# A change to a kernel

A Trainium2 kernel in Tile for eight cores. Each change is traced through the code before it is run; then its result is given, and at the end why.

## The inputs

From the reference program:

~~~python
kernel_name = 'mk_recurrent_d2_jaxref_r4_41cfc6'
~~~

The reference program's inputs, by name, type and shape, before any split over the cores:

~~~text
L0_attn_x: bfloat16 [4, 1024, 256]
L0_attn_qkv_w: bfloat16 [256, 768]
L0_attn_qkv_b: bfloat16 [768]
L0_attn_proj_w: bfloat16 [256, 256]
L0_attn_proj_b: bfloat16 [256]
L0_attn_rel_bias: bfloat16 [127, 16]
L0_ffn_w_router: bfloat16 [256, 32]
L0_ffn_w_gate: bfloat16 [32, 256, 256]
L0_ffn_w_up: bfloat16 [32, 256, 256]
L0_ffn_w_down: bfloat16 [32, 256, 256]
L1_attn_Wq: bfloat16 [256, 256]
L1_attn_bq: bfloat16 [256]
L1_attn_Wk: bfloat16 [256, 256]
L1_attn_bk: bfloat16 [256]
L1_attn_Wv: bfloat16 [256, 256]
L1_attn_bv: bfloat16 [256]
L1_ffn_Wg: bfloat16 [256, 8]
L1_ffn_bg: bfloat16 [8]
L1_ffn_W1: bfloat16 [8, 256, 1024]
L1_ffn_b1: bfloat16 [8, 1024]
L1_ffn_W2: bfloat16 [8, 1024, 256]
L1_ffn_b2: bfloat16 [8, 256]
~~~

## The kernel

This version passes the check below. Parts that the changes do not touch are left out, as marked.

~~~python
from contextlib import ExitStack
import numpy as np
import ml_dtypes
import concourse.bass as bass
import concourse.tile as tile
from concourse import mybir
F32 = mybir.dt.float32
BF = mybir.dt.bfloat16
U32 = mybir.dt.uint32
AF = mybir.ActivationFunctionType
OP = mybir.AluOpType
AX = mybir.AxisListType
GROUPS = [list(range(8))]
NB = 129
def input_shard_spec():
    ax = ("core_a", "core_b", "hbm")
    return {
        "L0_attn_x": (("core_a", "core_b"), "hbm", None),
        "L0_ffn_w_gate": (ax, None, None),
        "L0_ffn_w_up": (ax, None, None),
        "L0_ffn_w_down": (ax, None, None),
    }
def _consts():
    bf = ml_dtypes.bfloat16
    p = np.arange(128)
    ident = np.eye(128)
    ustrict = (p[:, None] < p[None, :]).astype(np.float64)
    uincl = (p[:, None] <= p[None, :]).astype(np.float64)
    nlow = -(p[:, None] >= p[None, :]).astype(np.float64)
    ones = np.ones((128, 128))
    seg = np.tile((np.arange(128) % 32 != 0)[None, :], (128, 1))
    iorow = np.repeat(np.arange(192)[None, :], 128, 0)
    ca = np.concatenate([ident, ones, iorow], 1).astype(bf)
    seg8 = np.tile((np.arange(64) % 8 != 0)[None, :], (128, 1))
    cb = np.concatenate([ustrict, uincl, nlow, seg, seg8], 1).astype(bf)
    bins = np.array(list(range(1, 128)) + [0, 128])
    e = np.arange(256)
    ang = 2 * np.pi * np.outer(e, bins) / 256
    Fr, Fi = np.cos(ang), -np.sin(ang)
    Fi[:, 127:] = 0
    Fm = np.concatenate([Fr, Fi], 1)
    fwd = Fm.reshape(2, 128, 258).transpose(1, 0, 2)
    wgt = np.where((bins == 0) | (bins == 128), 1.0, 2.0) / 256
    Ir = (np.cos(ang) * wgt).T
    Ii = (-np.sin(ang) * wgt).T[:127]
    inv = np.concatenate([Ir, Ii], 0).reshape(2, 128, 256).transpose(1, 0, 2)
    cf = np.concatenate([fwd.reshape(128, -1), inv.reshape(128, -1)], 1).astype(bf)
    ex = np.arange(32)
    core, e4 = ex // 4, ex % 4
    iota32 = np.tile(1.0 * ex, (128, 1))
    B1 = np.tile(1024.0 * e4 + 128 * core, (128, 1))
    B2 = np.tile(4096.0 + 32 * e4 - 128 - 1024 * e4, (128, 1))
    coef = np.tile(128.0 - 32 * np.arange(4), (128, 1))
    col = np.tile(np.arange(32.0), (128, 1))
    pp = p[:, None].astype(np.float64)
    mh = np.tile(np.array([-0.5] * 4 + [0.5, -1.0, 0, 0]), (128, 1))
    hmask = np.zeros((128, 8))
    for h in range(8):
        hmask[16 * h : 16 * h + 16, h] = 1
    cval = np.tile((np.arange(8) // 2)[None, :], (128, 1))
    cs = np.concatenate([iota32, B1, B2, coef, col, pp, mh, hmask, cval, pp + 1], 1).astype(np.float32)
    pc = np.zeros((8, 128, 24), np.float32)
    for r in range(8):
        pc[r, :, 0:4] = 4 * r + np.arange(4)
        pc[r, :, 4:12] = np.arange(8) < r
        pc[r, :, 12:20] = (np.arange(8) == r - 1) * (r % 2)
    hsel = np.zeros((16, 16, 64))
    for h in range(16):
        hsel[h, h] = 1
    hsel = hsel.reshape(16, 1024).astype(bf)
    return ca, cb, cf, cs, pc, hsel
class _InOrder:
    def __init__(self, tc, engine):
        self._tc, self._engine = tc, engine
    def __getattr__(self, name):
        fn = getattr(self._engine, name)
        return lambda *a, **k: self._tc.keep_in_program_order(fn(*a, **k))
def kernel(tc, ins, outs):
    nc = tc.nc
    V, S, G, PE = (_InOrder(tc, e) for e in (nc.vector, nc.scalar, nc.gpsimd, nc.tensor))
    SP = nc.sync
    out = outs[0]
    ca_np, cb_np, cf_np, cs_np, pc_np, hsel_np = _consts()
    ca_d = nc.inline_tensor(ca_np, name="ca")
    cb_d = nc.inline_tensor(cb_np, name="cb")
    cf_d = nc.inline_tensor(cf_np, name="cf")
    cs_d = nc.inline_tensor(cs_np, name="cs")
    pc_d = nc.inline_tensor(pc_np, name="pc")
    it_d = nc.inline_tensor(np.repeat(np.arange(1, 513, dtype=np.int16)[None, :], 128, 0), name="it512")
    x2_d = nc.dram_tensor("x2_d", [4, 128, 256], BF)
    hsel_d = nc.inline_tensor(hsel_np, name="hsel")
    y_all = nc.dram_tensor("y_all", [5, 8, 128, 256], BF)
    x_all = nc.dram_tensor("x_all", [128, 8, 1024], BF)
    with (
        tc.sbuf_pool(name="sb", bufs=1) as sb,
        tc.sbuf_pool(name="wk", bufs=2) as wk,
        tc.psum_pool(name="pg", bufs=4) as pg,
        ExitStack() as l0ps,
    ):
        pb = l0ps.enter_context(tc.psum_pool(name="pb", bufs=2))
        def T(name, shape, dt=F32, tag=None):
            return sb.tile(shape, dt, name=name, tag=tag or name)
        def P1(shape=(128, 512), dt=F32):
            return pg.tile(list(shape), dt, name="pg1", tag="pg1")
        def P2(shape=(128, 1024), dt=F32):
            return pb.tile(list(shape), dt, name="pb1", tag="pb1")
        def AG(dst, src, pattern, stream, sizes=None):
            with tc.collective(replica_groups=GROUPS, shared_outs=[dst], sems=1, stream=stream) as cc:
                (recv,) = cc.sems
                inc = cc.remote_dma_broadcast_einops(dst, src, remote_sem=recv, repeat=pattern)
                cc.wait_inc(recv, inc, acquire=[dst])
        x_sb = T("x_sb", [128, 4, 256], BF)
        wr = T("wr", [128, 2, 32], BF)
        ca = T("ca", [128, 448], BF)
        cb = T("cb", [128, 576], BF)
        cs = T("cs", [128, cs_np.shape[1]])
        pc = T("pc", [128, 24])
        xin = ins["L0_attn_x"][:, :, :].rearrange("b (c p) d -> p (b c) d", p=128)
        SP.dma_start(out=x_sb[:], in_=xin)
        nc.scalar.dma_start(out=ca[:], in_=ca_d[:, :])
        SP.dma_start(out=wr[:], in_=ins["L0_ffn_w_router"][:, :].rearrange("(k p) e -> p k e", p=128))
        nc.scalar.dma_start(out=cs[:], in_=cs_d[:, :])
        wqkv = T("wqkv", [128, 2, 768], BF)
        nc.scalar.dma_start(out=wqkv[:], in_=ins["L0_attn_qkv_w"][:, :].rearrange("(k p) e -> p k e", p=128))
        bq6 = T("bq6", [6, 128], BF)
        pid = SP.partition_id()
        SP.dma_start(out=pc[:], in_=pc_d[bass.ds(pid, 1), :, :].rearrange("o p k -> p (o k)"))
        SP.dma_start(out=cb[:], in_=cb_d[:, :])
        SP.dma_start(out=bq6[:], in_=ins["L0_attn_qkv_b"][:].rearrange("(m p) -> m p", p=128))
        relT = T("relT", [64, 64, 16], BF)
        rb = ins["L0_attn_rel_bias"][:, :]
        SP.dma_start(out=relT[:].rearrange("q j h -> q (j h)"), in_=bass.AP(rb.tensor, rb.offset, [[16, 64], [1, 1024]]))
        hsel = T("hsel", [16, 1024], BF)
        SP.dma_start(out=hsel[:], in_=hsel_d[:, :])
        def hold(inst, after, why):
            tc.add_manual_dep(
                inst.ins, after.ins.name, mybir.DependencyInfo(mybir.DependencyClass.Sync, mybir.DependencyReason.DATA), reason=why
            )
        wg = T("wg", [128, 4, 2, 256], BF)
        wu = T("wu", [128, 4, 2, 256], BF)
        wd = T("wd", [128, 4, 2, 256], BF)
        wp = T("wp", [128, 2, 256], BF)
        bp = T("bp", [1, 256], BF)
        cf = T("cf", [128, cf_np.shape[1]], BF)
        fwd = cf[:, 0:516].rearrange("p (k n) -> p k n", k=2)
        inv = cf[:, 516:1028].rearrange("p (k n) -> p k n", k=2)
        whr = T("whr", [128, 3, 2, 256], BF)
        bhr = T("bhr", [3, 256], BF)
        wg1 = T("wg1", [128, 2, 8], BF)
        bg1 = T("bg1", [1, 8], BF)
        b1r = T("b1r", [64, 128], BF)
        b2r = T("b2r", [8, 256], BF)
        it512 = T("it512", [128, 512], mybir.dt.int16)
        W1 = T("W1", [128, 8, 2, 1024], BF)
        W2 = T("W2", [128, 8, 8, 256], BF)
        def load_l0(after, which):
            for t, n in which:
                if n in ("gate", "up", "down"):
                    i = SP.dma_start(out=t[:].rearrange("p e k f -> p (e k) f"), in_=ins["L0_ffn_w_" + n][:, :, :].rearrange("e (k p) f -> p (e k) f", p=128))
                elif n == "w":
                    i = SP.dma_start(out=t[:], in_=ins["L0_attn_proj_w"][:, :].rearrange("(k p) e -> p k e", p=128))
                else:
                    i = SP.dma_start(out=t[:], in_=ins["L0_attn_proj_b"][:].unsqueeze(0))
                hold(i, after, "behind the routing exchange")
        def load_one(chain, o, i):
            d = SP.dma_start(out=o, in_=i)
            hold(d, chain[-2], "two loads in flight")
            chain.append(d)
        def load_l1(after):
            chain = [after, after]
            ld = lambda o, i: load_one(chain, o, i)
            ld(cf[:], cf_d[:, :])
            for i, n in enumerate("qkv"):
                ld(whr[:, i], ins["L1_attn_W" + n][:, :].rearrange("(k p) d -> p k d", p=128))
                ld(bhr[i : i + 1, :], ins["L1_attn_b" + n][:].unsqueeze(0))
            ld(wg1[:], ins["L1_ffn_Wg"][:, :].rearrange("(k p) e -> p k e", p=128))
            ld(bg1[:], ins["L1_ffn_bg"][:].unsqueeze(0))
            ld(b1r[:], ins["L1_ffn_b1"][:, :].rearrange("e (t p) -> (e t) p", p=128))
            ld(b2r[:], ins["L1_ffn_b2"][:, :])
            ld(it512[:], it_d[:, :])
            load_w(chain[-1], (0,))
        def load_w(after, es):
            chain = [after, after]
            ld = lambda o, i: load_one(chain, o, i)
            for e in es:
                ld(W1[:, e], ins["L1_ffn_W1"][e].rearrange("(k p) f -> p k f", p=128))
                ld(W2[:, e], ins["L1_ffn_W2"][e].rearrange("(t p) d -> p t d", p=128))
        ident, ones, iorow, io192 = ca[:, 0:128], ca[:, 128:256], ca[:, 256:384], ca[:, 256:448]
        ustr, uinc, nlow, seg = (cb[:, 128 * i : 128 * i + 128] for i in range(4))
        iota32, B1, B2 = cs[:, 0:32], cs[:, 32:64], cs[:, 64:96]
        coef, colv, pv = cs[:, 96:100], cs[:, 100:132], cs[:, 132:133]
        mh, hmask = cs[:, 133:141], cs[:, 141:149]
        cval, p1v, seg8 = cs[:, 149:157], cs[:, 157:158], cb[:, 512:576]
        myexp, prior, carsel = pc[:, 0:4], pc[:, 4:12], pc[:, 12:20]
        mm, tp = PE.matmul, PE.transpose
        vB = T("vB", [128, 8, 8, 2, 17], BF)
        G.memset(vB[:], 0.0)
        for h2 in range(2):
            G.memset(vB[64 * h2 : 64 * h2 + 64, :, :, h2, 16], 1.0)
        exc = T("exc", [128, 5, 32], BF)
        G.memset(exc[:, 0, :], 0.0)
        bias = T("bias", [64, 16, 64], BF)
        G.tensor_copy(out=bias[:], in_=relT[:, ::-1, :].rearrange("q j h -> q h j"))
        i2 = T("i2", [64, 2, 64], BF)
        for w in range(2):
            G.tensor_copy(out=i2[:, w, :], in_=ident[0:64, 0:64])
        def transpose_all(src, nm, tag=None):
            dst = T(nm, [128, 2, 512], BF, tag=tag)
            for k in range(2):
                pt = P1((128, 1024), BF)
                for c in range(4):
                    tp(out=pt[:, c * 128 : c * 128 + 128], in_=src[:, c, k * 128 : k * 128 + 128], identity=ident)
                (S.copy if k else V.tensor_copy)(out=dst[:, k, :], in_=pt[:, 0:512])
            return dst
        junk = T("junk", [128, 512], BF)
        V.memset(junk[:], 0.0)
# ... lines 217 to 219 left out
        def spin(n):
            jt = P1()
            for _ in range(n):
                mm(jt[:], junk[:, 0:128], junk[:], start=True, stop=True)
        spin(3)
        S.activation(out=warm[:], in_=one512[:, 0:1], func=AF.Sqrt)
# ... lines 226 to 246 left out
        def fill_iox(q):
            S.copy(out=iox[:, :, 8 * q : 8 * q + 8], in_=iorow.unsqueeze(2).to_broadcast([128, 128, 8]))
# ... lines 249 to 269 left out
        spin(3)
        with tc.collective(replica_groups=GROUPS, shared_outs=[ev[:]], sems=1, stream="idx") as cc:
            (recv,) = cc.sems
            inc = cc.remote_dma_broadcast_einops(ev[:], pay[:], remote_sem=recv, repeat="R p f -> S p R f")
            S.activation(out=rs1[:], in_=rs1[:], func=AF.Sqrt)
            fill_iox(1)
# ... lines 276 to 287 left out
            for c in range(4):
                G.tensor_tensor(out=exc[:, c + 1, :], in0=exc[:, c, :], in1=oh[:, c, :], op=OP.add)
            cc.wait_inc(recv, inc, acquire=[ev[:]])
        with tc.collective(replica_groups=GROUPS, shared_outs=[x_all[:, :, :]], sems=1, stream="xall") as cc:
            (recv,) = cc.sems
            inc = cc.remote_dma_broadcast_einops(x_all[:, :, :], xn[:].rearrange("p c d -> p (c d)"), remote_sem=recv, repeat="R p f -> S p R f")
            bcol = T("bcol", [128, 6])
            pt = P1((128, 1024), BF)
# ... lines 296 to 305 left out
            def qk(m, o):
                pp_ = P1()
                cc_ = slice(o + m * 128, o + m * 128 + 128)
                for k in range(2):
                    mm(pp_[:], wqkv[:, k, cc_], xnT[:, k, :], start=(k == 0), stop=(k == 1))
                if o == 0:
                    S.activation(out=qT[:, m, :], in_=pp_[:], func=AF.Identity, scale=0.25, bias=bcol[:, m : m + 1])
                else:
                    S.activation(out=kT[:, m, :], in_=pp_[:], func=AF.Identity, bias=bcol[:, 2 + m : 3 + m])
            def kmask(engine, m, hs):
                ks = kT[:, m, :].rearrange("p (w k) -> p w k", w=8)
                for h in hs:
                    if engine is S:
                        S.activation(out=kM[:, m, :, h, :], in_=ks, func=AF.Copy, scale=hmask[:, h : h + 1])
                    else:
                        engine.tensor_scalar(kM[:, m, :, h, :], ks, hmask[:, h : h + 1], None, OP.mult)
# ... lines 322 to 324 left out
            MB = T("MB", [128, 2, 4, 32], BF)
            M = T("M", E3, BF)
# ... lines 327 to 346 left out
            RH = T("RH", [128, 2, 2, 4, 32], BF)
# ... lines 348 to 393 left out
            S.activation(out=warm[:], in_=one512[:, 0:1], func=AF.Exp)
            cc.wait_inc(recv, inc, acquire=[x_all[:, :, :]])
        xg = T("xg", [128, 5, 256], BF)
        xrows = x_all[:, :, :].rearrange("p r (c d) -> (p r c) d", c=4)
        gats = []
        for t in (4, 0, 1, 2, 3):
            gat = G.indirect_dma_start(
                out=xg[:, t, :], out_offset=None, in_=xrows, in_offset=bass.IndirectOffsetOnAxis(ap=idx[:, t : t + 1], axis=0)
            )
            gats.append(gat)
        load_l0(gats[0], ((wd, "down"), (wp, "w"), (bp, "b")))
        ecnt = T("ecnt", [128, 8, 32])
# ... lines 406 to 408 left out
        def v_proj(wq):
            pp_ = P1()
            for w in range(4):
                ww = 4 * wq + w
                for h2 in range(2):
                    o_ = pp_[64 * h2 : 64 * h2 + 64, w * 128 : w * 128 + 128]
                    for k in range(2):
                        mm(o_, xnT[:, k, 64 * ww : 64 * ww + 64], wv4[:, k, h2], start=(k == 0), stop=(k == 1))
            for h2 in range(2):
                ps = slice(64 * h2, 64 * h2 + 64)
                S.copy(out=vB[ps, 4 * wq : 4 * wq + 4, :, h2, 0:16], in_=pp_[ps, :].rearrange("p (w a d) -> p w a d", w=4, a=8))
# ... lines 420 to 424 left out
        def a_scores(pr):
# ... lines 426 to 439 left out
            smx = wk.tile([128, 16], BF, name="smx", tag="smx")
# ... lines 441 to 443 left out
        def a_max(pr):
            sp, smx = at[pr]["sp"], at[pr]["smx"]
            ptm = P1((128, 1024), BF)
            tp(out=ptm[0:16, 0:128], in_=smx[:], identity=ident)
            mT = wk.tile([16, 128], BF, name="mT", tag="mT")
            V.tensor_copy(out=mT[:], in_=ptm[0:16, 0:128])
            at[pr]["mT"] = mT
        def a_exp(pr):
            sp, mT = at[pr]["sp"], at[pr]["mT"]
            for m in range(2):
                mm(sp[:, 512 * m : 512 * m + 512], mT[:], hsel[:, 512 * m : 512 * m + 512], start=False, stop=True, skip_group_check=True)
            pe_ = wk.tile([128, 1024], BF, name="pe_", tag="pe_")
            S.activation(out=pe_[:], in_=sp[:], func=AF.Exp)
            at[pr]["pe"] = pe_
        def a_tr(pr):
            pe_ = at[pr]["pe"]
            pt = P1((128, 1024), BF)
            for hp in range(8):
                tp(out=pt[:, hp * 128 : hp * 128 + 128], in_=pe_[:, hp * 128 : hp * 128 + 128], identity=ident)
            pT = wk.tile([128, 1024], BF, name="pT", tag="pT")
            V.tensor_copy(out=pT[:], in_=pt[:])
            at[pr]["pT"] = pT
        def a_av(pr):
# ... lines 467 to 479 left out
            rc = wk.tile([128, 16], F32, name="rc", tag="rc")
# ... lines 481 to 487 left out
        def a_aoT(pr):
            pt2 = P1((128, 1024), BF)
            for k in range(2):
                tp(out=pt2[:, k * 128 : k * 128 + 128], in_=aob[:, pr, k * 128 : k * 128 + 128], identity=ident)
            S.copy(out=aoT[:, :, pr * 128 : pr * 128 + 128], in_=pt2[:, 0:256].rearrange("p (k n) -> p k n", k=2))
        def a_out(pr):
            pp_ = P1()
            for k in range(2):
                mm(pp_[:, 0:256], aoT[:, k, pr * 128 : pr * 128 + 128], wp[:, k, :], start=(k == 0), stop=False)
            mm(pp_[:, 0:256], one512[:, 0:128], bpp[:], start=False, stop=True)
            S.mul(out=sO[:, pr, :], in_=pp_[:, 0:256], mul=0.5)
        WF = T("WF", [128, 3, 2, 258], BF)
        bF = T("bF", [1, 3, 258], BF)
        bhT = T("bhT", [128, 2, 3], BF)
        def wfreq(i):
            for m in range(2):
                pp_ = P1()
                for k in range(2):
                    mm(pp_[:, 0:258], whr[:, i, k, m * 128 : m * 128 + 128], fwd[:, k, :], start=(k == 0), stop=(k == 1))
                S.copy(out=WF[:, i, m, :], in_=pp_[:, 0:258])
            pp_ = P1()
            for k in range(2):
                mm(pp_[0:1, 0:258], bhT[:, k, i : i + 1], fwd[:, k, :], start=(k == 0), stop=(k == 1))
            S.copy(out=bF[:, i, :], in_=pp_[0:1, 0:258])
# ... lines 512 to 514 left out
        def x_tr(t):
            pt = P1((128, 1024), BF)
            for k in range(2):
                tp(out=pt[:, k * 128 : k * 128 + 128], in_=xg[:, t, k * 128 : k * 128 + 128], identity=ident)
            if t == 4:
                V.tensor_copy(out=xgT[:, :, :, 128:160], in_=pt[:, 0:256].rearrange("p (k e n) -> p k e n", k=2, e=4))
            else:
                V.tensor_copy(out=xgT[:, :, t, 0:128], in_=pt[:, 0:256].rearrange("p (k n) -> p k n", k=2))
        def f_up(e):
            for f in range(2):
                gu2 = P1()
                gp, up = gu2[:, 0:160], gu2[:, 160:320]
                for w, pp_ in ((wg, gp), (wu, up)):
                    for k in range(2):
                        mm(pp_, w[:, e, k, f * 128 : f * 128 + 128], xgT[:, k, e, :], start=(k == 0), stop=(k == 1))
                th = wk.tile([128, 160], F32, name="th", tag="th")
                S.activation(out=th[:], in_=gp, func=AF.Tanh, scale=0.5)
                gu = wk.tile([128, 160], F32, name="gu", tag="gu")
                V.scalar_tensor_tensor(out=gu[:], in0=th[:], scalar=1.0, in1=gp, op0=OP.add, op1=OP.mult)
                V.scalar_tensor_tensor(out=hx[:, e, f, :], in0=gu[:], scalar=0.5, in1=up, op0=OP.mult, op1=OP.mult)
        def f_down(e):
            yp = P1()
            for f in range(2):
                mm(yp[:, 0:256], hx[:, e, f, 0:128], wd[:, e, f, :], start=(f == 0), stop=(f == 1))
            S.copy(out=y_sb[:, e, :], in_=yp[:, 0:256])
# ... lines 540 to 602 left out
        ydst = [y_all[t, :, :, :] for t in range(5)]
        with tc.collective(replica_groups=GROUPS, shared_outs=ydst, sems=1, stream="y") as cc:
            (recv,) = cc.sems
            inc = 0
            for t in range(5):
                inc += cc.remote_dma_broadcast_einops(ydst[t], y_sb[:, t, :], remote_sem=recv, repeat="R p f -> S R p f")
            a_scores(3)
            a_av(0)
# ... lines 611 to 638 left out
            a_out(3)
            cc.wait_inc(recv, inc, acquire=ydst)
        yt = T("yt", [128, 4, 256], BF, tag="relT")
        yrows = y_all[:, :, :, :].rearrange("t r p d -> (t r p) d")
# ... lines 643 to 653 left out
        def x2_a(c):
            r = wk.tile([128, 256], F32, name="r", tag="r")
            V.scalar_tensor_tensor(out=r[:], in0=yt[:, c, :], scalar=ge[:, c : c + 1], in1=xn[:, c, :], op0=OP.mult, op1=OP.add)
            th2 = wk.tile([128, 256], F32, name="th2", tag="th2")
            S.activation(out=th2[:], in_=r[:], func=AF.Tanh, scale=0.5)
            rr[c] = (r, th2)
# ... lines 660 to 674 left out
        def x2_c(c):
            cc_ = slice(c, c + 1)
            V.tensor_scalar(xn2[:, c, :], x2[:, c, :], mv2[:, cc_, 0], rs2[:, cc_], OP.subtract, OP.mult)
            pt = P1((128, 1024), BF)
            for k in range(2):
                tp(out=pt[:, k * 128 : k * 128 + 128], in_=xn2[:, c, k * 128 : k * 128 + 128], identity=ident)
            S.copy(out=x2T[:, :, c * 128 : c * 128 + 128], in_=pt[:, 0:256].rearrange("p (k n) -> p k n", k=2))
# ... lines 682 to 689 left out
        x2_c(1)
        xrow = [SP.dma_start(out=x2_d[0:2, :, :].rearrange("c p d -> p c d"), in_=xn2[:, 0:2, :])]
        x2_b((2, 3))
        wfreq(1)
        x2_c(2)
        x2_c(3)
        xrow.append(SP.dma_start(out=x2_d[2:4, :, :].rearrange("c p d -> p c d"), in_=xn2[:, 2:4, :]))
        wfreq(2)
        glp = P1()
# ... lines 699 to 703 left out
        l0ps.close()
        pa = l0ps.enter_context(tc.psum_pool(name="pa", bufs=1))
        B48 = [128, 4, 8]
        l1 = T("l1", B48)
# ... lines 708 to 716 left out
        S.activation(out=pe1[:], in_=pe1[:], func=AF.Exp)
# ... lines 718 to 751 left out
        def cmul(dst, a, b, conj):
            ta = wk.tile([128, 2, NB], F32, name="ta", tag="th")
            tb = wk.tile([128, 2, NB], F32, name="tb", tag="gu")
            V.tensor_tensor(out=ta[:], in0=a, in1=b, op=OP.mult)
            V.tensor_tensor(out=tb[:, 0, :], in0=a[:, 0, :], in1=b[:, 1, :], op=OP.mult)
            V.tensor_tensor(out=tb[:, 1, :], in0=a[:, 1, :], in1=b[:, 0, :], op=OP.mult)
            V.tensor_tensor(out=dst[:, 0, :], in0=ta[:, 0, :], in1=ta[:, 1, :], op=OP.add if conj else OP.subtract)
            V.tensor_tensor(out=dst[:, 1, :], in0=tb[:, 1, :], in1=tb[:, 0, :], op=OP.subtract if conj else OP.add)
        xk2 = lambda c: xk[:, c].rearrange("p a n -> p (a n)")
        def freq(c, i):
            pp_ = P1()
            for k in range(2):
                mm(pp_[:, 0:258], x2T[:, k, c * 128 : c * 128 + 128], WF[:, i, k, :], start=(k == 0), stop=False)
            mm(pp_[:, 0:258], one512[:, 0:128], bF[:, i, :], start=False, stop=True)
            S.copy(out=f[:, c, i].rearrange("p a n -> p (a n)"), in_=pp_[:, 0:258])
        def power(c):
            sq = wk.tile([128, 3, 2, NB], F32, name="sq", tag="pe_")
            V.tensor_tensor(out=sq[:], in0=f[:, c], in1=f[:, c], op=OP.mult)
            V.tensor_tensor(out=mag[:, c], in0=sq[:, :, 0, :], in1=sq[:, :, 1, :], op=OP.add)
            cmul(raw[:, c], f[:, c, 1], f[:, c, 2], False)
        def units():
            mflat = mag[:].rearrange("p c b n -> p c (b n)")
            S.activation(out=mflat, in_=mflat, func=AF.Sqrt)
            V.tensor_scalar(mflat, mflat, 1e-8, None, OP.add)
            V.tensor_tensor(out=mag[:, :, 1, :], in0=mag[:, :, 1, :], in1=mag[:, :, 2, :], op=OP.mult)
            V.reciprocal(out=mag[:, :, 1, :], in_=mag[:, :, 1, :])
            for c in range(4):
                V.tensor_tensor(out=xk[:, c], in0=raw[:, c], in1=mag[:, c, 1, :].unsqueeze(1).to_broadcast([128, 2, NB]), op=OP.mult)
        def units_q():
            for c in range(4):
                V.reciprocal(out=mag[:, c, 0, :], in_=mag[:, c, 0, :])
# ... lines 783 to 806 left out
        def unbind_a(c):
# ... lines 808 to 814 left out
            o_ = wk.tile([128, 2, NB], BF, name="o_", tag="o_")
            oc = wk.tile([128, 2, NB], F32, name="oc", tag="r")
# ... lines 817 to 819 left out
        def unbind_b(c):
            of = ob[c][:].rearrange("p a n -> p (a n)")
            pt2 = P1((128, 1024), BF)
            for k in range(2):
                tp(out=pt2[:, k * 128 : k * 128 + 128], in_=of[:, k * 128 : k * 128 + 128], identity=ident)
            oT = wk.tile([128, 2, 128], BF, name="oT", tag="oT")
            V.tensor_copy(out=oT[:], in_=pt2[:, 0:256].rearrange("p (k n) -> p k n", k=2))
            ob[c] = oT
        def unbind_c(c):
            oT = ob[c]
            pp_ = P1()
            for k in range(2):
                mm(pp_[:, 0:256], oT[:, k, :], inv[:, k, :], start=(k == 0), stop=(k == 1))
            V.tensor_scalar(s1[:, c, :], pp_[:, 0:256], 0.5, None, OP.mult)
# ... lines 834 to 853 left out
        RJ = lambda j: RH2[:].rearrange("p q e j -> p (q e) j")[:, :, j]
# ... lines 855 to 864 left out
        for h in range(2):
            ps = slice(64 * h, 64 * h + 64)
            ev_ = lambda q: sl[ps, 1, q].rearrange("p (b t) -> p b t", t=2)[:, :, h]
            V.scalar_tensor_tensor(out=tv[ps, 8:12], in0=ev_(0), scalar=128.0, in1=ev_(1), op0=OP.mult, op1=OP.add)
        ix2 = T("ix2", [128, 12], U32)
        V.tensor_scalar(ix2[:], tv[:], -1.0, 0.0, OP.add, OP.max)
        xg2 = T("xg2", [128, 12, 256], BF, tag="iox")
        order = []
        for b in range(4):
            order += [2 * b, 8 + b, 2 * b + 1]
        x2rows = x2_d[:, :, :].rearrange("c p d -> (c p) d")
        for t in order:
            gi = G.indirect_dma_start(
                out=xg2[:, t, :], out_offset=None, in_=x2rows, in_offset=bass.IndirectOffsetOnAxis(ap=ix2[:, t : t + 1], axis=0)
            )
            for x_ in xrow:
                hold(gi, x_, "rows written")
        V.tensor_tensor(out=ws[:, 0:8], in0=sl[:, 0, 2], in1=sl[:, 0, 3], op=OP.add)
        for h in range(2):
            ps = slice(64 * h, 64 * h + 64)
            ev_ = lambda q: sl[ps, 1, q].rearrange("p (b t) -> p b t", t=2)[:, :, h]
            V.tensor_tensor(out=ws[ps, 8:12], in0=ev_(2), in1=ev_(3), op=OP.add)
        PTt = [T("PT0", [128, 4, 512], BF, tag="wu")] + [T("PT%d" % i, [128, 2, 512], BF, tag=g) for i, g in enumerate(("xg", "xgT", "hx", "y_sb"), 1)]
        PT = [PTt[0][:, i] for i in range(4)] + [PTt[1 + i // 2][:, i % 2] for i in range(8)]
        PT = {t: PT[n] for n, t in enumerate(order)}
        def place(t):
            V.tensor_scalar(PT[t], it512[:], tv[:, t : t + 1], None, OP.is_equal)
        freq(1, 2)
        for i in range(3):
            freq(2, i)
        cw = T("cw", B48)
        ok = [T("ok0", B48), T("ok1", B48)]
        for k in range(2):
            V.tensor_tensor(
                out=ok[k][:],
                in0=iota32[:, 0:8].unsqueeze(1).to_broadcast(B48),
                in1=if2[:, :, k : k + 1].to_broadcast(B48),
                op=OP.is_equal,
            )
            V.tensor_tensor(out=ok[k][:], in0=ok[k][:], in1=w12[:, :, k : k + 1].to_broadcast(B48), op=OP.mult)
        V.tensor_tensor(out=cw[:], in0=ok[0][:], in1=ok[1][:], op=OP.add)
        lostk = lost[:].rearrange("p (c k) -> p c k", c=4)
        cwo = T("cwo", B48)
        for k in range(2):
            V.tensor_tensor(out=ok[k][:], in0=ok[k][:], in1=lostk[:, :, k : k + 1].to_broadcast(B48), op=OP.mult)
        V.tensor_tensor(out=cwo[:], in0=ok[0][:], in1=ok[1][:], op=OP.add)
        lsum = T("lsum", [128, 1], BF)
        V.tensor_reduce(out=lsum[:], in_=lost[:], axis=AX.X, op=OP.max)
        nlp = P1()
        mm(nlp[0:1, 0:1], lsum[:], ones[:, 0:1], start=True, stop=True)
        nlost = T("nlost", [1, 1], mybir.dt.int32)
        V.tensor_copy(out=nlost[:], in_=nlp[0:1, 0:1])
        cwb = T("cwb", B48, BF)
        V.tensor_copy(out=cwb[:], in_=cw[:])
        cwT = T("cwT", [8, 512], BF)
        pt = P1((128, 1024), BF)
        for c in range(4):
            tp(out=pt[0:8, c * 128 : c * 128 + 128], in_=cwb[:, c, :], identity=ident)
        S.copy(out=cwT[:], in_=pt[0:8, 0:512])
        acc = pa.tile([128, 1024], F32, name="acc", tag="acc")
        for b in range(2):
            mm(acc[:, 512 * b : 512 * b + 512], junk[:, 0:128], junk[:], start=True, stop=False)
        ac = lambda c: acc[:, 256 * c : 256 * c + 256]
        for c in range(4):
            mm(ac(c), cwT[:, c * 128 : c * 128 + 128], b2r[:], start=False, stop=False)
        x2g = T("x2g", [128, 2, 8, 192], BF, tag="OHs")
        hTs, yb = {}, {}
        def g_tr(t):
            pt = P1((128, 1024), BF)
            for k in range(2):
                tp(out=pt[:, k * 128 : k * 128 + 128], in_=xg2[:, t, k * 128 : k * 128 + 128], identity=ident)
            if t < 8:
                V.tensor_copy(out=x2g[:, :, t, 0:128], in_=pt[:, 0:256].rearrange("p (k n) -> p k n", k=2))
            else:
                e = 2 * (t - 8)
                V.tensor_copy(out=x2g[:, :, e : e + 2, 128:192], in_=pt[:, 0:256].rearrange("p (k e n) -> p k e n", k=2, e=2))
        def up(e):
            hTs[e] = T("hT", [128, 8, 192], BF, tag=("wqkv", "whr")[e % 2])
            for q in range(4):
                pp_ = P1()
                for f2 in range(2):
                    ft = 2 * q + f2
                    for k in range(2):
                        mm(pp_[:, 192 * f2 : 192 * f2 + 192], W1[:, e, k, ft * 128 : ft * 128 + 128], x2g[:, k, e, :], start=(k == 0), stop=(k == 1))
                for f2 in range(2):
                    ft = 2 * q + f2
                    S.activation(out=hTs[e][:, ft, :], in_=pp_[:, 192 * f2 : 192 * f2 + 192], func=AF.Gelu_apprx_tanh, bias=b1T[:, e * 8 + ft : e * 8 + ft + 1])
        def evac(t, yp):
            y_ = wk.tile([128, 256], BF, name="y2", tag="y2")
            S.activation(out=y_[:], in_=yp, func=AF.Copy, scale=ws[:, t : t + 1])
            yb[t] = y_
        def down(e):
            yA = py.tile([128, 256], F32, name="yA", tag="yA")
            for ft in range(8):
                mm(yA[:], hTs[e][:, ft, 0:128], W2[:, e, ft, :], start=(ft == 0), stop=(ft == 7))
            evac(e, yA[:])
            if e % 2 == 0:
                yb["B"] = py.tile([128, 256], F32, name="yB", tag="yB")
            h = e % 2
            for ft in range(8):
                mm(yb["B"][64 * h : 64 * h + 64, :], hTs[e][:, ft, 128:192], W2[:, e, ft, :], start=(ft == 0), stop=(ft == 7))
            if h:
                evac(8 + e // 2, yb["B"][:])
        def combine(t, last=False):
            for c in range(4):
                mm(ac(c), PT[t][:, c * 128 : c * 128 + 128], yb[t][:], start=False, stop=False)
        def overflow():
            ET = mybir.EngineType
            n = nc.values_load(nlost[0:1, 0:1], engines=(ET.PE, ET.DVE, ET.Activation), min_val=0, max_val=128)
            with tc.If(n > 0):
                for e in range(8):
                    for c in range(4):
                        hy = T("hO", [128, 10, 128], BF, tag="iox")
                        hO, y_ = hy[:, 0:8], hy[:, 8:10].rearrange("p a n -> p (a n)")
                        for q in range(2):
                            pp_ = P1()
                            for f4 in range(4):
                                for k in range(2):
                                    ft = 4 * q + f4
                                    nc.tensor.matmul(pp_[:, 128 * f4 : 128 * f4 + 128], W1[:, e, k, ft * 128 : ft * 128 + 128], x2T[:, k, c * 128 : c * 128 + 128], start=(k == 0), stop=(k == 1))
                            for f4 in range(4):
                                ft = 4 * q + f4
                                nc.scalar.activation(out=hO[:, ft, :], in_=pp_[:, 128 * f4 : 128 * f4 + 128], func=AF.Gelu_apprx_tanh, bias=b1T[:, e * 8 + ft : e * 8 + ft + 1])
                        yo = P1()
                        for ft in range(8):
                            nc.tensor.matmul(yo[:, 0:256], hO[:, ft, :], W2[:, e, ft, :], start=(ft == 0), stop=(ft == 7))
                        nc.vector.tensor_scalar(y_, yo[:, 0:256], cwo[:, c, e : e + 1], None, OP.mult)
                        nc.tensor.matmul(ac(c), ident, y_, start=False, stop=False)
        py = l0ps.enter_context(tc.psum_pool(name="py", bufs=1))
        power(0)
        for t in order[0:3]:
            g_tr(t)
        power(1)
        for e in range(8):
            up(e)
            if e == 0:
                for i in range(3):
                    freq(3, i)
                for t in order[3:5]:
                    g_tr(t)
                for t in order[0:3]:
                    place(t)
                power(2)
            elif 2 * e + 1 < 8 or e < 7:
                nxt = e + 2
                if nxt < 8:
                    for t in ((nxt, 8 + nxt // 2) if nxt % 2 == 0 else (nxt,)):
                        g_tr(t)
                if e + 1 < 8:
                    for t in ((e + 1, 8 + (e + 1) // 2) if (e + 1) % 2 == 0 else (e + 1,)):
                        if t not in order[0:3]:
                            place(t)
            if e == 1:
                power(3)
            if e == 2:
                units()
            if e > 0:
                down(e - 1)
            if e > 1:
                combine(e - 2)
                if e % 2 and e > 2:
                    combine(8 + (e - 3) // 2)
            if e == 3:
                carry()
                units_q()
            if e == 4:
                unbind_a(0)
            if e == 5:
                unbind_a(1)
                unbind_b(0)
            if e == 6:
                unbind_a(2)
                unbind_b(1)
                unbind_c(0)
                unbind_a(3)
            if e == 7:
                unbind_b(2)
                unbind_c(1)
                overflow()
        unbind_b(3)
        unbind_c(2)
        down(7)
        combine(6)
        unbind_c(3)
        combine(7)
        combine(11)
        for b in range(2):
            mm(acc[:, 512 * b : 512 * b + 512], junk[:, 0:128], junk[:], start=False, stop=True)
        fin = T("fin", [128, 4, 256], BF, tag="xT")
        for c in range(4):
            th3 = wk.tile([128, 256], F32, name="th2", tag="th2")
            S.activation(out=th3[:], in_=ac(c), func=AF.Tanh, scale=0.5)
            r = wk.tile([128, 256], F32, name="r3", tag="r")
            V.scalar_tensor_tensor(out=r[:], in0=th3[:], scalar=1.0, in1=ac(c), op0=OP.add, op1=OP.mult)
            V.tensor_tensor(out=r[:], in0=r[:], in1=s1[:, c, :], op=OP.mult)
            V.tensor_tensor(out=fin[:, c, :], in0=r[:], in1=x2[:, c, :], op=OP.add)
        oall = T("oall", [128, 4, 8, 256], BF, tag="kM")
        o4 = out[:, :, :].rearrange("b s d -> (b s) d").rearrange("(r c p) d -> c p r d", r=8, p=128)
        odst = [oall[:, c] for c in range(4)]
        with tc.collective(replica_groups=GROUPS, shared_outs=odst, sems=4, stream="out") as cc:
            incs = []
            for c in range(4):
                incs.append(cc.remote_dma_broadcast_einops(odst[c], fin[:, c, :], remote_sem=cc.sems[c], repeat="R p f -> S p R f"))
            for c in range(4):
                cc.wait_inc(cc.sems[c], incs[c], acquire=[odst[c]])
        for c in range(4):
            SP.dma_start(out=o4[c], in_=oall[:, c])
~~~

## The check

Each version is built for the chip and then run in the instruction-level simulator with its race detector on. The run must end, and the outputs must be finite and agree with the reference within bounds. A version can fail by a data race, a semaphore race, a deadlock, NaN or inf, wrong values, a read of memory that it has not written, or a refusal by the build. The simulator fills memory that was never written with NaN and refuses most reads of bytes that still belong to an earlier tile. Tile gives a tile its slot at its first write; tiles of one tag take their slots in the order in which the code first writes them, while other ready work may be reordered; a deadlock over slots is found when the kernel is built.

## Change 1, to the kernel above

~~~diff
--- before.py
+++ after.py
@@ -4,6 +4,7 @@
 import concourse.bass as bass
 import concourse.tile as tile
 from concourse import mybir
+from concourse.replica_groups import get_dma_mask_from_physical, logical_to_physical_core_id
 F32 = mybir.dt.float32
 BF = mybir.dt.bfloat16
 U32 = mybir.dt.uint32
@@ -1062,10 +1063,26 @@
         o4 = out[:, :, :].rearrange("b s d -> (b s) d").rearrange("(r c p) d -> c p r d", r=8, p=128)
         odst = [oall[:, c] for c in range(4)]
         with tc.collective(replica_groups=GROUPS, shared_outs=odst, sems=4, stream="out") as cc:
-            incs = []
+            POOL = [mybir.EngineType.Pool]
+            def rank0(arm):
+                return logical_to_physical_core_id(arm.logical - arm.logical % 8, arm.node_id_4)
+            def mask(arm, r):
+                mine = logical_to_physical_core_id(arm.logical - arm.logical % 8 + r, arm.node_id_4)
+                return get_dma_mask_from_physical(mine, rank0(arm))
             for c in range(4):
-                incs.append(cc.remote_dma_broadcast_einops(odst[c], fin[:, c, :], remote_sem=cc.sems[c], repeat="R p f -> S p R f"))
+                for arm in tc.SwitchCoreId(POOL):
+                    r = arm.logical % 8
+                    cc.remote_dma(
+                        oall[:, c, r, :],
+                        fin[:, c, :],
+                        remote_sem=cc.sems[c],
+                        pid=rank0(arm) % 8,
+                        routing_id=arm.pa.rid,
+                        dma_engine_mask=mask(arm, r),
+                    )
             for c in range(4):
-                cc.wait_inc(cc.sems[c], incs[c], acquire=[odst[c]])
+                for arm in tc.SwitchCoreId(POOL):
+                    if arm.logical % 8 == 0:
+                        cc.wait_inc(cc.sems[c], sum(mask(arm, r).bit_count() for r in range(8)), acquire=[odst[c]])
         for c in range(4):
             SP.dma_start(out=o4[c], in_=oall[:, c])
~~~

### Trace

1. The hunks, in order.
 - Import: adds `get_dma_mask_from_physical` and `logical_to_physical_core_id`. No memory is touched.
 - Helpers: `POOL`, `rank0(arm)` and `mask(arm, r)`, all plain Python, the two functions evaluated per arm.
 - Send: four `cc.remote_dma_broadcast_einops(odst[c], fin[:, c, :], ...)` become, per c and per core arm, one `cc.remote_dma` from `fin[:, c, :]` to `oall[:, c, r, :]`, with `pid=rank0(arm) % 8` and semaphore `cc.sems[c]`.
 - Wait: `cc.wait_inc` moves under `if arm.logical % 8 == 0`, with a sum of mask bits as its count.
 - Unchanged around it: `oall` (tag "kM"), `o4`, `odst`, and the closing loop `SP.dma_start(out=o4[c], in_=oall[:, c])`.

2. Names and shapes. `rank0` and `mask` are defined before the first loop that calls them, and `r` is set in each arm before it is used. `fin[:, c, :]` is [128, 256] BF. `oall` is [128, 4, 8, 256] BF, so `oall[:, c, r, :]` is [128, 256] BF. Both ends are SBUF, with the same dtype and element count, and the partition axis is dim 0 in each. No cast is asked for. The local name `mask` hides no earlier name that the tail of the printed code uses. Space does not grow: no new tile appears.

3. Which bytes does each send fill? For c = 0, rank 0 sends to slot r = 0, rank 3 to slot r = 3 and rank 7 to slot r = 7. The same holds for c = 2 and c = 3. Per partition, slot (c, r) is bytes 2·(c·2048 + r·256) up to 512 bytes further. For c = 0, r = 3 that is 1536 to 2047; for c = 3, r = 7 it is 15872 to 16383. The 32 sends are disjoint and together fill all 16384 bytes of one `oall`. That layout agrees with `o4`, whose `(r c p)` order gives partition p, rank r, columns d for each c. So slot order is not the fault.

4. Where does that filled `oall` lie? The destination core is `pid=rank0(arm) % 8`, and `rank0(arm)` takes `arm.logical - arm.logical % 8`. For arms 0, 3 and 7 this is logical core 0 each time. Every send therefore goes to rank 0. The removed call had `repeat="R p f -> S p R f"`, in which the S axis placed a copy in every receiving core. After the change, the `oall` of ranks 1 to 7 receives nothing from any send: rank 3's own data goes to rank 0 too, since no arm has a local copy.

5. Semaphore counts on rank 0. For each c, eight senders add to `cc.sems[c]` of rank 0, and the awaited value is `sum(mask(arm, r).bit_count() for r in range(8))`. In that sum `arm` is rank 0's arm, and `mask(arm, r)` rebuilds the sender's physical id from r, with the same `rank0` as destination. The sender of rank 3 used `mask(arm, 3)` with its own arm, whose base is the same. The two agree if `node_id_4` agrees for the eight cores. Whether an increment per mask bit is exactly what `remote_dma` posts is builder behaviour that the printed lines do not show. The Trainium skill's DMA page says that intermediate values do not tell which bytes have landed; waiting for the full total of all eight senders respects that warning if the count is right. There are four semaphores, one per c, so increments of c = 1 cannot meet the wait of c = 0.

6. Could ranks 1 to 7 hang? Their arms carry sends only; the test `arm.logical % 8 == 0` gives them no wait. With no wait on their `cc.sems[c]` and no increments there, nothing of theirs stays unsatisfied on these semaphores. The wait removed for these ranks also took with it `acquire=[odst[c]]`, the step after which the received bytes may be read.

7. Source side: is `fin` complete when sent? `V.tensor_tensor(out=fin[:, c, :], ...)` for c = 0 to 3 writes each slice before the collective in code order, and the new sends name the same slices as the removed ones. Tile generates the semaphore for that read after write. Closed by the operand `fin[:, c, :]` itself.

8. Slot takeover on rank 0. `oall` takes the slot of tag "kM", whose earlier tile is `kM`, last used by the attention scores in lines partly left out. The collective still lists `shared_outs=odst`, so the destination is declared as before. Whether a direct `remote_dma` waits for rank 0's readiness in the same way is not visible, and nothing is rested on it.

9. Who reads `oall`? `for c in range(4): SP.dma_start(out=o4[c], in_=oall[:, c])` stands outside any arm. It therefore runs on all eight cores. On rank 0, c = 0 reads [128, 8, 256], all eight slots of which were filled. On rank 5, c = 0 reads the same shape from rank 5's own SBUF, 4096 bytes per partition, and c = 3 reads bytes 12288 to 16383. Step 4 shows that no instruction writes any of those bytes under the name `oall` on rank 5.

10. What lies there instead? The tile's tag is "kM". `kmask` writes `kM[:, m, :, h, :]` through `S.activation` or `engine.tensor_scalar`, on every core, since nothing selects cores there. With 2 values of m, 8 windows, 8 h and 64 keys, those writes cover 16384 bytes per partition, as large as `oall`, if all h are masked (the calls are left out). So ranks 1 to 7 read bytes that still belong to the earlier tile. The simulator refuses such a read, so stale values or NaN need not reach an output first.

11. Does any guard close this? The only rank test in the change wraps the `wait_inc`, not the store. `shared_outs=odst` declares that the exchange writes these views, which satisfies tracking that goes by declared accesses, but it moves no bytes. Even if only rank 0's `out` were compared, the read on ranks 1 to 7 still executes.

12. Ranking. The read on ranks 1 to 7 happens on every schedule, because no sender targets them. An unwaited read on those ranks could also be seen as unordered, but no send writes there for it to race with. A builder refusal of the per-arm wait or of the send's arguments is possible, yet no printed line points to it. If the read were let through, their outputs would hold old masked keys, a wrong-values result. The forecast is a refused read in `SP.dma_start(out=o4[c], in_=oall[:, c])` on a core other than rank 0.

Verdict before the run: it reads memory that it has not written, or goes out of bounds (chance of passing: 10 in 100).

### Result

The version read memory that it had not written, or went out of bounds.

~~~text
concourse.bass_interp.WorkerFailure: Worker process crashed during simulation: 3 (exit code 1), 4 (exit code 1), 8 (exit code 1)
Worker 3 raised RuntimeError: Attempt to read data for sbuf tensor oall_3233 (id: 289) accessed memory that's potentially conflicting with
- hr__1085 (line 103, id: 162)
(The other workers' errors are in this exception's `raised`, and on stderr.)
~~~

## Trying a fix

Steps 4, 9 and 10 found this. Worker 3's refused tensor `oall_3233` (id 289) is the store's source on a core that receives nothing; `hr__1085` (line 103, id 162), likely a later user of that slot than `kM`, still holds its bytes. The store needs the rank 0 test.

~~~diff
--- before.py
+++ after.py
@@ -1085,4 +1085,6 @@
                     if arm.logical % 8 == 0:
                         cc.wait_inc(cc.sems[c], sum(mask(arm, r).bit_count() for r in range(8)), acquire=[odst[c]])
-        for c in range(4):
-            SP.dma_start(out=o4[c], in_=oall[:, c])
+        for arm in tc.SwitchCoreId([mybir.EngineType.SP]):
+            if arm.logical % 8 == 0:
+                for c in range(4):
+                    SP.dma_start(out=o4[c], in_=oall[:, c])
~~~

Only rank 0 now reads `oall`, and there all 32 slots are sent and each store waits for its declared count. Ranks 1 to 7 no longer touch unwritten bytes. The main risk is their `out`, which stays unwritten: if the check compares every core's output, NaN follows. Smaller risks are the count of mask bits, which the first fault may have hidden, and a switch on the SP engine. Chance of passing: 58 in 100.

The patched version passed the check.

The pass shows that a store on rank 0 alone is enough for the check, that a switch on SP builds, and that the mask-bit count is met in the simulator; the patched version was not run on a chip. It does not show whether `out` is one buffer or one per core. The patch cures the fault and gives up the result's store by ranks 1 to 7. That `hr_` took the slot after `kM` is a guess at left-out lines.

## Why change 1 failed

The rule comes from the stated check: most reads of bytes that still belong to an earlier tile are refused, and this store's read is one of them. In the passing kernel `repeat="R p f -> S p R f"` pushed to every core, so the same store read received data on each of them.

The empty arms of the wait do not hold the store back for good: a dependent after the join waits for the largest count over the arms, and the join pads the other arms up to it. A rank without data therefore still reaches the store.

By the code, seven cores would store stale bytes to `out` on a chip too. Whether those overwrite rank 0's rows or fill separate copies is not printed, and not run.

The trace in hindsight. Steps 4 and 9 decided it: a single destination, then a store on all cores. The counts in steps 3, 9 and 10 recount correctly.

Step 8, "whose earlier tile is `kM`", is false at the reported read: the message names `hr__1085`. Step 10 repeats this by taking `kM` as the owner, resting on left-out allocations, and at the reported read step 12's "old masked keys" falls with it.

Step 12, "An unwaited read on those ranks", is false, and step 6 lets the wait vanish there in the same way: the join pads the empty arms up to the largest count.

The first result settles that the build accepts the per-arm sends and wait. The patched version's pass shows that step 5's mask-bit count is met on rank 0 and that step 8's doubt about readiness does no harm in the simulator; both stand unchanged there.

To carry over. When an all-core broadcast becomes sends to one rank, check that every later read of the destination tile is confined to that rank, or reads only bytes that its own core has received or written under that tile's name; a wait inside one arm does not confine a store placed after the join.
